# A change to a kernel

A Trainium2 kernel in Tile for eight cores. Each change is traced through the code before it is run; then its result is given, and at the end why.

## The inputs

From the reference program:

~~~python
kernel_name = 'mk_adaln_d1_jaxref_r4_593f93'
~~~

The reference program's inputs, by name, type and shape, before any split over the cores:

~~~text
L0_attn_hidden_states: bfloat16 [4, 512, 512]
L0_attn_q_w: bfloat16 [512, 512]
L0_attn_q_b: bfloat16 [512]
L0_attn_k_w: bfloat16 [512, 512]
L0_attn_k_b: bfloat16 [512]
L0_attn_v_w: bfloat16 [512, 512]
L0_attn_v_b: bfloat16 [512]
L0_attn_o_w: bfloat16 [512, 512]
L0_attn_o_b: bfloat16 [512]
L0_ffn_W1: bfloat16 [2048, 512]
L0_ffn_W2: bfloat16 [512, 2048]
L0_ffn_W3: bfloat16 [2048, 512]
L0_c: bfloat16 [4, 512]
L0_wmod: bfloat16 [512, 3072]
~~~

## The kernel

This version passes the check below.

~~~python
import ml_dtypes
import numpy as np
import concourse.bass as bass
import concourse.tile as tile
from concourse import mybir
from concourse.libnrt import PhysicalAddress, get_dma_mask_from_physical, logical_to_physical_core_id
BF = mybir.dt.bfloat16
F32 = mybir.dt.float32
ACTF = mybir.ActivationFunctionType
OP = mybir.AluOpType
P = 128
ET = mybir.EngineType
ALL = ("core_a", "core_b", "hbm")
def input_shard_spec():
    return {
        "L0_attn_hidden_states": (("core_a", "core_b"), "hbm", None),
        "L0_attn_q_w": (ALL, None),
        "L0_attn_k_w": (ALL, None),
        "L0_attn_v_w": (ALL, None),
        "L0_attn_o_w": (ALL, None),
        "L0_ffn_W1": (ALL, None),
        "L0_ffn_W2": (ALL, None),
        "L0_ffn_W3": (ALL, None),
        "L0_wmod": (None, ALL),
    }
def _hadamard(n):
    h = np.ones((1, 1))
    while h.shape[0] < n:
        h = np.block([[h, h], [h, -h]])
    return h
def _consts():
    c = np.zeros((P, 3 * P), np.float32)
    c[:, 0:P] = np.eye(P)
    c[:, P : 2 * P] = np.kron(np.eye(8), _hadamard(16))
    c[:, 2 * P : 3 * P] = _hadamard(P)
    return c.astype(ml_dtypes.bfloat16)
def kernel(tc: tile.TileContext, ins: dict, outs: list) -> None:
    nc = tc.nc
    with tc.manual_schedule(engines={ET.PE, ET.Activation, ET.DVE, ET.Pool, ET.SP}):
        _body(tc, nc, ins, outs)
def _rank_phys(arm, rank):
    return logical_to_physical_core_id(arm.logical - arm.logical % 8 + rank, arm.node_id_4)
def _route(src, dst, node):
    pa = PhysicalAddress.from_phys(dst, node_id=node)
    return {"pid": pa.pnc, "routing_id": pa.rid, "dma_engine_mask": get_dma_mask_from_physical(src, dst)}
def _body(tc, nc, ins, outs):
    out = outs[0]
    x_in = ins["L0_attn_hidden_states"][:, :, :].flatten_outer_dims()
    cst_d = nc.inline_tensor(_consts(), name="cst")
    groups = [list(range(8))]
    V, S, PE = nc.vector, nc.scalar, nc.tensor
    def after(inst, dep):
        tc.add_manual_dep(
            inst.ins,
            dep.ins.name,
            mybir.DependencyInfo(mybir.DependencyClass.Sync, mybir.DependencyReason.DATA),
            reason="late load",
        )
    with tc.sbuf_pool(name="sb", bufs=1) as sb, tc.psum_pool(name="ps", bufs=1) as ps:
        def T(shape, dt, name):
            return sb.tile(shape, dt, name=name)
        def tp(shape):
            return ps.tile(shape, BF, name="mm", tag="mm", bufs=5)
        def mm(shape):
            return ps.tile(shape, F32, name="mm", tag="mm", bufs=5)
        def res(shape):
            return ps.tile(shape, F32, name="res", tag="res", bufs=3)
        identt = T([P, P], BF, "identt")
        cst = T([P, 2 * P], BF, "cst")
        wk = T([64, 512], BF, "wk")
        wv = T([64, 512], BF, "wv")
        wq = T([64, 512], BF, "wq")
        wo = T([64, 512], BF, "wo")
        w1 = T([P, 2, 512], BF, "w1")
        w3 = T([P, 2, 512], BF, "w3")
        w2 = T([P, 8, P], BF, "w2")
        wm = T([P, 4, 384], BF, "wm")
        xt = T([P, 2, 512], BF, "xt")
        ct = T([4, 512], BF, "ct")
        qb4 = T([4, P], BF, "qb4")
        kbz = T([P, 512], BF, "kbz")
        obz = T([P, 512], BF, "obz")
        vbz = T([P, 512], BF, "vbz")
        tiny = T([1, 2], F32, "tiny")
        bd_r = T([P, 4, 4, 33], BF, "bd_r")
        warm = T([P, 512], BF, "warm")
        V.memset(tiny[:], 0.0)
        V.memset(bd_r[:], 0.0)
        V.memset(warm[:], 0.0)
        V.memset(kbz[:], 0.0)
        V.memset(vbz[:], 0.0)
        V.memset(obz[:], 0.0)
        nc.sync.dma_start(out=identt[:], in_=cst_d[:, 0:P])
        S.dma_start(out=ct[:], in_=ins["L0_c"][:, :])
        nc.gpsimd.dma_start(out=wk[:], in_=ins["L0_attn_k_w"][:, :])
        nc.gpsimd.dma_start(out=wm[:], in_=ins["L0_wmod"][:, :].rearrange("(k p) c -> p k c", p=P))
        nc.sync.dma_start(out=xt[:, 0, :], in_=x_in[0:P, :])
        nc.sync.dma_start(out=xt[:, 1, :], in_=x_in[P : 2 * P, :])
        nc.sync.dma_start(out=wv[:], in_=ins["L0_attn_v_w"][:, :])
        nc.sync.dma_start(out=kbz[0:1, :], in_=ins["L0_attn_k_b"][:].rearrange("(k p) -> k p", k=1))
        nc.sync.dma_start(out=qb4[:], in_=ins["L0_attn_q_b"][:].rearrange("(k p) -> k p", p=P))
        nc.sync.dma_start(out=wq[:], in_=ins["L0_attn_q_w"][:, :])
        nc.sync.dma_start(out=wo[:], in_=ins["L0_attn_o_w"][:, :])
        nc.sync.dma_start(out=vbz[0:1, :], in_=ins["L0_attn_v_b"][:].rearrange("(k p) -> k p", k=1))
        nc.sync.dma_start(out=obz[0:1, :], in_=ins["L0_attn_o_b"][:].rearrange("(k p) -> k p", k=1))
        ident = identt[:]
        bdh = cst[:, 0:P]
        h128 = cst[:, P : 2 * P]
        sel = T([P, P], BF, "sel")
        V.memset(sel[:], 0.0)
        V.memset(sel[0:1, :], 1.0)
        nhalf = T([P, 2], F32, "nhalf")
        V.memset(nhalf[:], -0.5)
        vaug = T([P, 2, 16, 33], BF, "vaug")
        V.memset(vaug[:, :, :, 32:33], 1.0)
        bd_l = T([P, 4, 4, 33], BF, "bd_l")
        V.memset(bd_l[:], 0.0)
        S.activation(tiny[:, 1:2], tiny[:, 0:1], ACTF.Silu)
        batch = V.snap(V.partition_id() // 2)
        wkT_l = T([P, 4, 64], BF, "wkT_l")
        wvT_l = T([P, 4, 64], BF, "wvT_l")
        wqT_l = T([P, 4, 64], BF, "wqT_l")
        woT_l = T([P, 4, 64], BF, "woT_l")
        w13T_l = [[T([P, 4, P], BF, f"w13T_l{a}{w}") for w in range(2)] for a in range(2)]
        w2T_l = T([P, 16, 64], BF, "w2T_l")
        mod_l = T([P, 3, 4], F32, "mod_l")
        ych = [(0, 0, 256), (0, 256, 512), (1, 0, 256), (1, 256, 512)]
        y_l = [T([P, hi - lo], BF, f"y_l{c}") for c, (t, lo, hi) in enumerate(ych)]
        wkT = T([P, 8, 4, 64], BF, "wkT")
        wvT = T([P, 8, 4, 64], BF, "wvT")
        wqT = T([P, 4, 8, 64], BF, "wqT")
        woT = T([P, 8, 4, 64], BF, "woT")
        w13T = [[T([P, 8, 4, P], BF, f"w13T{a}{w}") for w in range(2)] for a in range(2)]
        w2T = T([P, 8, 16, 64], BF, "w2T")
        mod_g = T([P, 8, 3, 4], F32, "mod_g")
        y_g = [T([P, 8, hi - lo], BF, f"y_g{c}") for c, (t, lo, hi) in enumerate(ych)]
        with tc.collective(
            replica_groups=groups,
            shared_outs=[t[:] for t in (wkT, wvT, wqT, woT, *w13T[0], *w13T[1], w2T, mod_g, bd_r, *y_g)],
            sems=15,
        ) as cc:
            sems = iter(cc.sems)
            def gather(dst, src, pat):
                s = next(sems)
                inc = cc.remote_dma_broadcast_einops(dst[:], src, remote_sem=s, repeat=pat)
                cc.wait_inc(s, inc, acquire=[dst[:]])
            def copy(eng, dst, src):
                return (V.tensor_copy if eng == 0 else S.copy)(dst, src)
            def prep4(nat, rows, dst, eng):
                pt = tp([P, 4, rows])
                for i in range(4):
                    PE.transpose(pt[:, i, :], nat[:, i * P : (i + 1) * P], ident[0:rows, 0:rows])
                src = pt[:] if len(dst.shape) == 3 else pt[:].rearrange("p a (w c) -> p w a c", w=2)
                return copy(eng, dst, src)
            def prep_tr(nat):
                pt = tp([P, 4, P])
                for i in range(4):
                    PE.transpose(pt[:, i, :], nat[:, i * P : (i + 1) * P], ident)
                return pt
            def fill(n):
                pf = mm([P, 512])
                for _ in range(n):
                    PE.matmul(pf[:], warm[:, 0:P], warm[:], start=True, stop=True)
            fill(4)
            ksem = next(sems)
            def k_gather(p0):
                return cc.remote_dma_broadcast_einops(wkT[p0 : p0 + 64], wkT_l[p0 : p0 + 64], remote_sem=ksem, repeat="R p a b -> S p R a b")
            st1 = T([P, 2, 6], F32, "st1")
            mv1 = T([P, 2, 2], F32, "mv1")
            rs1 = T([P, 2], F32, "rs1")
            n1 = T([P, 2, 512], BF, "n1")
            def ln_stat(src, t, st, mv, rs):
                V.bn_stats(st[:, t, :], src)
                V.bn_aggr(mv[:, t, :], st[:, t, :])
                V.tensor_scalar(rs[:, t : t + 1], mv[:, t, 1:2], 1e-5, None, OP.add)
                nc.gpsimd.tensor_tensor(rs[:, t : t + 1], rs[:, t : t + 1], nhalf[:, t : t + 1], OP.pow)
            def ln_apply(src, dst, t, mv, rs):
                return V.tensor_scalar(dst[:, t, :], src, mv[:, t, 0:1], rs[:, t : t + 1], OP.subtract, OP.mult)
            sc = T([4, 512], BF, "sc")
            S.activation(sc[:], ct[:], ACTF.Silu)
            S.activation(tiny[:, 1:2], tiny[:, 0:1], ACTF.Exp)
            scT = T([P, 4, 4], BF, "scT")
            pt = tp([P, 4, 4])
            for k in range(4):
                PE.transpose(pt[:, k, :], sc[:, k * P : (k + 1) * P], ident[0:4, 0:4])
            copy(0, scT[:], pt[:])
            prep4(wk, 64, wkT_l[:], 0)
            kinc = k_gather(0)
            fill(2)
            ln_stat(xt[:, 0, :], 0, st1, mv1, rs1)
            pm = mm([P, 3, 4])
            for j in range(3):
                for k in range(4):
                    PE.matmul(pm[:, j, :], wm[:, k, j * P : (j + 1) * P], scT[:, k, :], start=(k == 0), stop=(k == 3))
            copy(1, mod_l[:], pm[:])
            gather(mod_g, mod_l[:], "R p a b -> S p R a b")
            kinc += k_gather(64)
            cc.wait_inc(ksem, kinc, acquire=[wkT[:]])
            prep4(wv, 64, wvT_l[:], 1)
            prep4(wq, 64, wqT_l[:], 1)
            pks = [res([P, 512]) for _ in range(2)]
            for t in range(2):
                PE.matmul(pks[t][:], sel[:], kbz[:], start=True, stop=False)
            ln_stat(xt[:, 1, :], 1, st1, mv1, rs1)
            gather(wvT, wvT_l[:], "R p a b -> S p R a b")
            ln_apply(xt[:, 0, :], n1, 0, mv1, rs1)
            ln_apply(xt[:, 1, :], n1, 1, mv1, rs1)
            gather(wqT, wqT_l[:], "R p a c -> S p a R c")
            mod = T([P, 24], F32, "mod")
            mg = mod_g[:].rearrange("p r j b -> p (r j) b")
            V.tensor_copy(mod[:], mg[:, :, bass.ds(batch, 1)].rearrange("p a b -> p (a b)"))
            modv = mod[:].rearrange("p (c i) -> p c i", c=6)
            sc1 = T([P, 2, 4], F32, "sc1")
            V.tensor_scalar(sc1[:], modv[:, 1:5:3, :], 1.0, None, OP.add)
            def hT_tr(n_, t, nv):
                pts = [tp([P, nv, P]), tp([P, 4 - nv, P])]
                for i in range(4):
                    b_ = i >= nv
                    PE.transpose(pts[b_][:, i - b_ * nv, :], n_[:, t, i * P : (i + 1) * P], ident)
                return [pts[i >= nv][:, i - (i >= nv) * nv, :] for i in range(4)]
            def hT_ev(src, t, nv):
                last = None
                for i in range(4):
                    s, b = sc1[:, 0, i : i + 1], modv[:, 0, i : i + 1]
                    o = hT[:, i, t * P : (t + 1) * P]
                    if i >= nv:
                        last = S.activation(o, src[i], ACTF.Identity, bias=b, scale=s)
                    else:
                        V.tensor_scalar(o, src[i], s, b, OP.mult, OP.add)
                return last
            hT = T([P, 4, 256], BF, "hT")
            h0 = hT_tr(n1, 0, 2)
            fill(1)
            h1 = hT_tr(n1, 1, 3)
            hT_ev(h0, 0, 2)
            hT_ev(h1, 1, 3)
            fill(1)
            prep4(wo, 64, woT_l[:], 0)
            gather(woT, woT_l[:], "R p a c -> S p R a c")
            pt = tp([P, 4])
            PE.transpose(pt[:], qb4[:], ident[0:4, 0:4])
            gsel = T([P, 2, 4], F32, "gsel")
            gabs = T([P, 2, 4], F32, "gabs")
            gcol = T([P, 2, 4], BF, "gcol")
            gm = modv[:, 2:6:3, :]
            V.tensor_scalar(gsel[:], gm, 0.0, 0.5, OP.is_ge, OP.subtract)
            V.scalar_tensor_tensor(gabs[:], gm, -1.0, gm, OP.mult, OP.max)
            V.tensor_scalar(gabs[:], gabs[:], 0.25, 2.0, OP.max, OP.mult)
            V.tensor_tensor(gcol[:], gsel[:], gabs[:], OP.mult)
            qbc = T([P, 3, 4], F32, "qbc")
            V.tensor_scalar(qbc[:, 0, :], pt[:], -1.0, None, OP.mult)
            V.tensor_scalar(qbc[:, 1, :], pt[:], 1.0, None, OP.add)
            V.tensor_copy(qbc[:, 2, :], pt[:])
            gbc = [T([P, 512], BF if n == 0 else F32, f"gbc{n}") for n in range(3)]
            def gate_mm(n, alloc=mm):
                pg = alloc([P, 512])
                for i in range(4):
                    PE.matmul(pg[:, i * P : (i + 1) * P], gcol[:, n, i : i + 1].to_broadcast([P, P]), ident, start=True, stop=True)
                return pg
            kp = T([P, 2, 512], BF, "kp")
            ke = T([P, 2, 512], BF, "ke")
            pv = [mm([P, 512])]
            pqs = {}
            qpT = T([P, 4, 256], BF, "qpT")
            qe = T([P, 4, 256], BF, "qe")
            gob = T([P, 512], BF, "gob")
            wos = T([P, 4, 8, 64], BF, "wos")
            v16 = "p (h e) -> p h e"
            def k_mm(t):
                for i in range(4):
                    PE.matmul(pks[t][:], hT[:, i, t * P : (t + 1) * P], wkT[:, :, i, :], start=False, stop=(i == 3))
            def k_relu(t):
                return S.activation(ke[:, t, :], pks[t][:], ACTF.Relu, scale=-1.0)
            def k_exp(t):
                S.activation(ke[:, t, :], ke[:, t, :], ACTF.Exp, scale=-1.0)
            def k_max(t):
                V.scalar_tensor_tensor(kp[:, t, :], pks[t][:], 1.0, ke[:, t, :], OP.add, OP.max)
            def q_mm(m):
                pq = pqs[m] = mm([P, 256])
                for i in range(4):
                    PE.matmul(pq[:], wqT[:, i, 2 * m : 2 * m + 2, :].rearrange("p r c -> p (r c)"), hT[:, i, :], start=(i == 0), stop=(i == 3))
            def q_relu(m):
                S.activation(qe[:, m, :], pqs[m][:], ACTF.Relu, bias=qbc[:, 0, m : m + 1], scale=-1.0)
            def q_exp(m):
                S.activation(qe[:, m, :], qe[:, m, :], ACTF.Exp, scale=-1.0)
            def q_max(m):
                V.scalar_tensor_tensor(qpT[:, m, :], pqs[m][:], qbc[:, 1, m : m + 1], qe[:, m, :], OP.add, OP.max)
            def wos_scale(i):
                nc.gpsimd.tensor_tensor(wos[:, i], woT[:, :, i, :], gbc[0][:].rearrange("p (r c) -> p r c", c=64), OP.mult)
            def w13_gather(a, w):
                gather(w13T[a][w], w13T_l[a][w][:], "R p a b -> S p R a b")
            k_mm(0)
            late = k_relu(0)
            k_exp(0)
            for dst, src in (
                (w1[:], ins["L0_ffn_W1"][:, :].rearrange("(a p) i -> p a i", p=P)),
                (w3[:], ins["L0_ffn_W3"][:, :].rearrange("(a p) i -> p a i", p=P)),
                (cst[:], cst_d[:, P : 3 * P]),
                (w2[:], ins["L0_ffn_W2"][:, :].flatten().rearrange("(g p f) -> p g f", p=P, f=P)),
            ):
                after(nc.sync.dma_start(out=dst, in_=src), late)
            k_mm(1)
            k_relu(1)
            k_exp(1)
            PE.matmul(pv[0][:], sel[:], vbz[:], start=True, stop=False)
            pg = gate_mm(0, res)
            for i in range(4):
                PE.matmul(pv[0][:], hT[:, i, 0:P], wvT[:, :, i, :], start=False, stop=(i == 3))
            S.copy(vaug[:, 0, :, 0:32], pv[0][:].rearrange(v16, e=32))
            k_max(0)
            V.tensor_copy(gbc[0][:], pg[:])
            k_max(1)
            q_mm(0)
            q_relu(0)
            q_exp(0)
            wos_scale(0)
            for h in range(2):
                hs = slice(256 * h, 256 * h + 256)
                pvh = mm([P, 256])
                PE.matmul(pvh[:], sel[:], vbz[:, hs], start=True, stop=False)
                for i in range(4):
                    PE.matmul(pvh[:], hT[:, i, P : 2 * P], wvT[:, 4 * h : 4 * h + 4, i, :], start=False, stop=(i == 3))
                copy(h, vaug[:, 1, 8 * h : 8 * h + 8, 0:32], pvh[:].rearrange(v16, e=32))
            q_max(0)
            V.tensor_tensor(gob[:], gbc[0][:], obz[:], OP.mult)
            q_mm(1)
            q_relu(1)
            pkv = [res([P, 2, 132]) for _ in range(2)]
            for g in range(4):
                for t in range(2):
                    PE.matmul(pkv[g // 2][:, g % 2, :], kp[:, t, g * P : (g + 1) * P], vaug[:, t, 4 * g : 4 * g + 4, :], start=(t == 0), stop=(t == 1))
            for j in range(4):
                sl = slice(32 * j, 32 * j + 32)
                for hf in range(2):
                    copy(hf, bd_l[sl, j, 2 * hf : 2 * hf + 2, :], pkv[hf][sl, :, 33 * j : 33 * j + 33])
            kvsem = next(sems)
            for arm in tc.SwitchCoreId([ET.Pool], n=256):
                rank = arm.logical % 8
                rt = _route(_rank_phys(arm, rank), _rank_phys(arm, rank ^ 1), arm.node_id_4)
                for j in range(4):
                    sl = slice(32 * j, 32 * j + 32)
                    cc.remote_dma(bd_r[sl, j], bd_l[sl, j], remote_sem=kvsem, **rt)
                cc.wait_inc(kvsem, 4 * rt["dma_engine_mask"].bit_count(), acquire=[bd_r[:]])
            q_mm(2)
            q_mm(3)
            q_exp(1)
            q_relu(2)
            q_exp(2)
            q_max(1)
            V.tensor_scalar(qe[:, 3, :], pqs[3][:], qbc[:, 2, 3:4], 0.0, OP.add, OP.min)
            S.activation(qe[:, 3, :], qe[:, 3, :], ACTF.Exp)
            q_max(2)
            q_max(3)
            wos_scale(1)
            prep4(w1[:, 0, :], P, w13T_l[0][0][:], 1)
            w13_gather(0, 0)
            wos_scale(2)
            wos_scale(3)
            po0 = res([P, 512])
            po1 = [res([P, 256]) for _ in range(2)]
            halves = [(slice(256 * h, 256 * h + 256), slice(4 * h, 4 * h + 4)) for h in range(2)]
            S.activation(tiny[:, 1:2], tiny[:, 0:1], ACTF.Silu)
            at = T([P, 2, 512], BF, "at")
            atT = T([P, 4, 256], BF, "atT")
            zr = T([P, 2, 16], F32, "zr")
            pas = {}
            def attn_mm(t, hf):
                pa = pas[t, hf] = mm([P, 8, 33])
                for g in range(2):
                    gg = 2 * hf + g
                    for b, bd in enumerate((bd_l, bd_r)):
                        PE.matmul(pa[:, 4 * g : 4 * g + 4, :], qpT[:, gg, t * P : (t + 1) * P], bd[:, :, gg, :], start=(b == 0), stop=(b == 1))
            def attn_norm(t, hf):
                pa, z = pas[t, hf], zr[:, t, 8 * hf : 8 * hf + 8]
                V.tensor_scalar(z, pa[:, :, 32], 1e-6, None, OP.add)
                V.reciprocal(z, z)
                V.tensor_tensor(
                    at[:, t, 256 * hf : 256 * hf + 256].rearrange("p (h e) -> p h e", e=32),
                    pa[:, :, 0:32],
                    z.unsqueeze(2).to_broadcast([P, 8, 32]),
                    OP.mult,
                )
            def res_mm(t, h=None):
                p, dsl = (po0, slice(0, 512)) if t == 0 else (po1[h], halves[h][0])
                PE.matmul(p[:], ident, xt[:, t, dsl], start=True, stop=False)
                PE.matmul(p[:], sel[:], gob[:, dsl], start=False, stop=False)
            attn_mm(0, 0)
            attn_mm(1, 0)
            res_mm(0)
            res_mm(1, 0)
            attn_mm(0, 1)
            attn_mm(1, 1)
            res_mm(1, 1)
            for t in range(2):
                for hf in range(2):
                    attn_norm(t, hf)
            pts = [tp([P, 4, P]) for _ in range(2)]
            def at_tr(t):
                for i in range(4):
                    PE.transpose(pts[t][:, i, :], at[:, t, i * P : (i + 1) * P], ident)
                S.copy(atT[:, :, t * P : (t + 1) * P], pts[t][:])
            def o_mm0(rng):
                for i in rng:
                    PE.matmul(po0[:], atT[:, i, 0:P], wos[:, i], start=False, stop=(i == 3))
            u = T([P, 1024], BF, "u")
            at_tr(0)
            prep4(w3[:, 0, :], P, w13T_l[0][1][:], 1)
            w13_gather(0, 1)
            p10 = prep_tr(w1[:, 1, :])
            o_mm0(range(2))
            at_tr(1)
            S.copy(w13T_l[1][0][:], p10[:])
            w13_gather(1, 0)
            o_mm0(range(2, 4))
            for h, (dsl, rsl) in enumerate(halves):
                for i in range(4):
                    PE.matmul(po1[h][:], atT[:, i, P : 2 * P], wos[:, i, rsl, :], start=False, stop=(i == 3))
            pus = [mm([P, 512]) for _ in range(2)]
            for c in range(2):
                for g in range(4):
                    PE.matmul(pus[c][:, g * P : (g + 1) * P], w2[:, 4 * c + g, :], bdh, start=True, stop=True)
            p11 = prep_tr(w3[:, 1, :])
            S.copy(w13T_l[1][1][:], p11[:])
            w13_gather(1, 1)
            for c in range(2):
                copy(1, u[:, 512 * c : 512 * c + 512], pus[c][:])
            for c in range(2):
                pw = mm([P, 32, 16])
                PE.matmul(pw[:], h128, u[:, 512 * c : 512 * c + 512], start=True, stop=True)
                S.mul(w2T_l[:].rearrange("p h d -> p d h")[:, 32 * c : 32 * c + 32, :], pw[:], 2048.0 ** -0.5)
            pg = gate_mm(1)
            n2 = T([P, 2, 512], BF, "n2")
            st2 = T([P, 2, 2, 6], F32, "st2")
            mv2 = T([P, 2, 2], F32, "mv2")
            rs2 = T([P, 2], F32, "rs2")
            nm2 = T([P, 2], F32, "nm2")
            h2T = T([P, 4, 256], BF, "h2T")
            x2g = T([P, 2, 512], BF, "x2g")
            def rstd2(t):
                V.tensor_scalar(rs2[:, t : t + 1], mv2[:, t, 1:2], 1e-5, None, OP.add)
                nc.gpsimd.tensor_tensor(rs2[:, t : t + 1], rs2[:, t : t + 1], nhalf[:, t : t + 1], OP.pow)
            def negmr(t):
                V.scalar_tensor_tensor(nm2[:, t : t + 1], mv2[:, t, 0:1], -1.0, rs2[:, t : t + 1], OP.mult, OP.mult)
            def h2_tr(t, nv):
                pts = [tp([P, nv, P]), tp([P, 4 - nv, P])]
                for i in range(4):
                    b_ = i >= nv
                    PE.transpose(pts[b_][:, i - b_ * nv, :], n2[:, t, i * P : (i + 1) * P], ident)
                return [pts[i >= nv][:, i - (i >= nv) * nv, :] for i in range(4)]
            def h2_ev(src, t, i, eng):
                s, b = sc1[:, 1, i : i + 1], modv[:, 3, i : i + 1]
                o = h2T[:, i, t * P : (t + 1) * P]
                if eng:
                    S.activation(o, src[i], ACTF.Identity, bias=b, scale=s)
                else:
                    V.tensor_scalar(o, src[i], s, b, OP.mult, OP.add)
            V.bn_stats(st2[:, 0, 0, :], po0[:])
            V.bn_aggr(mv2[:, 0, :], st2[:, 0, 0, :])
            rstd2(0)
            for h in range(2):
                V.bn_stats(st2[:, 1, h, :], po1[h][:])
            negmr(0)
            S.activation(n2[:, 0, :], po0[:], ACTF.Identity, bias=nm2[:, 0:1], scale=rs2[:, 0:1])
            V.bn_aggr(mv2[:, 1, :], st2[:, 1])
            rstd2(1)
            V.tensor_copy(gbc[1][:], pg[:])
            fill(2)
            h0 = h2_tr(0, 3)
            negmr(1)
            V.tensor_scalar(n2[:, 1, 0:256], po1[0][:], mv2[:, 1, 0:1], rs2[:, 1:2], OP.subtract, OP.mult)
            S.activation(n2[:, 1, 256:512], po1[1][:], ACTF.Identity, bias=nm2[:, 1:2], scale=rs2[:, 1:2])
            for i in range(4):
                h2_ev(h0, 0, i, i // 3)
            h1 = h2_tr(1, 2)
            for i in range(4):
                h2_ev(h1, 1, i, i // 2)
            gather(w2T, w2T_l[:], "R p a b -> S p R a b")
            hid = T([P, 16, 256], BF, "hid")
            sl_ = [T([P, 256], BF, f"silu{i}") for i in range(3)]
            order = [(a, r) for a in range(2) for r in range(8)]
            def up_mm(pu, a, r, sl):
                for w in range(2):
                    for i in range(4):
                        PE.matmul(pu[:, w, sl], w13T[a][w][:, r, i, :], h2T[:, i, sl], start=(i == 0), stop=(i == 3))
            head = [mm([P, 2, 256]) for _ in range(2)]
            for t in range(2):
                for n in range(2):
                    up_mm(head[n], *order[n], slice(t * P, (t + 1) * P))
            for n, (a, r) in enumerate(order):
                j = 2 * r + a
                if n < 2:
                    pu = head[n]
                else:
                    pu = mm([P, 2, 256])
                    up_mm(pu, a, r, slice(0, 256))
                s = sl_[n % 3]
                S.activation(s[:], pu[:, 0, :], ACTF.Silu)
                V.tensor_tensor(hid[:, j, :], s[:], pu[:, 1, :], OP.mult)
                if n < 8:
                    ps_ = slice(64 * n, 64 * n + 64)
                    V.reciprocal(gbc[2][:, ps_], gbc[1][:, ps_])
                if n == 8:
                    V.tensor_tensor(x2g[:, 0, :], po0[:], gbc[2][:], OP.mult)
                if n in (9, 10):
                    ds_ = halves[n - 9][0]
                    V.tensor_tensor(x2g[:, 1, ds_], po1[n - 9][:], gbc[2][:, ds_], OP.mult)
            for c, (t, lo, hi) in enumerate(ych):
                acc = res([P, hi - lo])
                PE.matmul(acc[:], ident, x2g[:, t, lo:hi], start=True, stop=False)
                for n, (a, r) in enumerate(order):
                    j = 2 * r + a
                    PE.matmul(acc[:], hid[:, j, t * P : (t + 1) * P], w2T[:, lo // 64 : hi // 64, j, :], start=False, stop=(n == 15))
                V.tensor_tensor(y_l[c][:], acc[:], gbc[1][:, lo:hi], OP.mult)
            ysems = [next(sems) for _ in ych]
            for arm in tc.SwitchCoreId([ET.Pool], n=256):
                rank = arm.logical % 8
                src, dst = _rank_phys(arm, rank), _rank_phys(arm, 0)
                for c in range(len(ych)):
                    cc.remote_dma(y_g[c][:, rank, :], y_l[c][:], remote_sem=ysems[c], **_route(src, dst, arm.node_id_4))
                if rank == 0:
                    inc = sum(_route(_rank_phys(arm, r), dst, arm.node_id_4)["dma_engine_mask"].bit_count() for r in range(8))
                    for c in range(len(ych)):
                        cc.wait_inc(ysems[c], inc, acquire=[y_g[c][:]])
        ov = out[:, :, :].flatten_outer_dims().rearrange("(r t p) d -> t p r d", t=2, p=P)
        with tc.If(nc.sync.partition_id() == 0):
          for c, (t, lo, hi) in enumerate(ych):
            nc.sync.dma_start(out=ov[t][:, :, lo:hi], in_=y_g[c][:])
~~~

## The check

Each version is built for the chip and then run in the instruction-level simulator with its race detector on. The run must end, and the outputs must be finite and agree with the reference within bounds. A version can fail by a data race, a semaphore race, a deadlock, NaN or inf, wrong values, a read of memory that it has not written, or a refusal by the build. The simulator fills memory that was never written with NaN and refuses most reads of bytes that still belong to an earlier tile. Tile gives a tile its slot at its first write; tiles of one tag take their slots in the order in which the code first writes them, while other ready work may be reordered; a deadlock over slots is found when the kernel is built.

## Change 1, to the kernel above

~~~diff
--- before.py
+++ after.py
@@ -314,6 +314,7 @@
             q_relu(0)
             q_exp(0)
             wos_scale(0)
+            wos_scale(1)
             for h in range(2):
                 hs = slice(256 * h, 256 * h + 256)
                 pvh = mm([P, 256])
@@ -343,23 +344,22 @@
                 cc.wait_inc(kvsem, 4 * rt["dma_engine_mask"].bit_count(), acquire=[bd_r[:]])
             q_mm(2)
             q_mm(3)
+            pw1 = prep_tr(w1[:, 0, :])
+            V.tensor_scalar(qe[:, 2, :], pqs[2][:], qbc[:, 2, 2:3], 0.0, OP.add, OP.min)
             q_exp(1)
-            q_relu(2)
-            q_exp(2)
+            S.activation(qe[:, 2, :], qe[:, 2, :], ACTF.Exp)
+            q_relu(3)
+            q_exp(3)
             q_max(1)
-            V.tensor_scalar(qe[:, 3, :], pqs[3][:], qbc[:, 2, 3:4], 0.0, OP.add, OP.min)
-            S.activation(qe[:, 3, :], qe[:, 3, :], ACTF.Exp)
             q_max(2)
-            q_max(3)
-            wos_scale(1)
-            prep4(w1[:, 0, :], P, w13T_l[0][0][:], 1)
-            w13_gather(0, 0)
             wos_scale(2)
             wos_scale(3)
             po0 = res([P, 512])
             po1 = [res([P, 256]) for _ in range(2)]
             halves = [(slice(256 * h, 256 * h + 256), slice(4 * h, 4 * h + 4)) for h in range(2)]
-            S.activation(tiny[:, 1:2], tiny[:, 0:1], ACTF.Silu)
+            S.copy(w13T_l[0][0][:], pw1[:])
+            w13_gather(0, 0)
+            S.activation(tiny[:, 1:2], tiny[:, 0:1], ACTF.Sqrt)
             at = T([P, 2, 512], BF, "at")
             atT = T([P, 4, 256], BF, "atT")
             zr = T([P, 2, 16], F32, "zr")
@@ -370,14 +370,18 @@
                     gg = 2 * hf + g
                     for b, bd in enumerate((bd_l, bd_r)):
                         PE.matmul(pa[:, 4 * g : 4 * g + 4, :], qpT[:, gg, t * P : (t + 1) * P], bd[:, :, gg, :], start=(b == 0), stop=(b == 1))
-            def attn_norm(t, hf):
-                pa, z = pas[t, hf], zr[:, t, 8 * hf : 8 * hf + 8]
-                V.tensor_scalar(z, pa[:, :, 32], 1e-6, None, OP.add)
-                V.reciprocal(z, z)
+            def z_of(t, hf):
+                return zr[:, t, 8 * hf : 8 * hf + 8]
+            def z_recip(hf):
+                for t in range(2):
+                    V.tensor_scalar(z_of(t, hf), pas[t, hf][:, :, 32], 1e-6, None, OP.add)
+                for t in range(2):
+                    V.reciprocal(z_of(t, hf), z_of(t, hf))
+            def at_mul(t, hf):
                 V.tensor_tensor(
                     at[:, t, 256 * hf : 256 * hf + 256].rearrange("p (h e) -> p h e", e=32),
-                    pa[:, :, 0:32],
-                    z.unsqueeze(2).to_broadcast([P, 8, 32]),
+                    pas[t, hf][:, :, 0:32],
+                    z_of(t, hf).unsqueeze(2).to_broadcast([P, 8, 32]),
                     OP.mult,
                 )
             def res_mm(t, h=None):
@@ -386,49 +390,47 @@
                 PE.matmul(p[:], sel[:], gob[:, dsl], start=False, stop=False)
             attn_mm(0, 0)
             attn_mm(1, 0)
+            z_recip(0)
+            q_max(3)
             res_mm(0)
             res_mm(1, 0)
             attn_mm(0, 1)
             attn_mm(1, 1)
             res_mm(1, 1)
-            for t in range(2):
-                for hf in range(2):
-                    attn_norm(t, hf)
-            pts = [tp([P, 4, P]) for _ in range(2)]
+            pg = gate_mm(1)
+            at_mul(0, 0)
+            z_recip(1)
+            at_mul(0, 1)
+            at_mul(1, 0)
+            at_mul(1, 1)
             def at_tr(t):
-                for i in range(4):
-                    PE.transpose(pts[t][:, i, :], at[:, t, i * P : (i + 1) * P], ident)
-                S.copy(atT[:, :, t * P : (t + 1) * P], pts[t][:])
+                pt = tp([P, 4, P])
+                for i in range(4):
+                    PE.transpose(pt[:, i, :], at[:, t, i * P : (i + 1) * P], ident)
+                S.copy(atT[:, :, t * P : (t + 1) * P], pt[:])
             def o_mm0(rng):
                 for i in rng:
                     PE.matmul(po0[:], atT[:, i, 0:P], wos[:, i], start=False, stop=(i == 3))
             u = T([P, 1024], BF, "u")
             at_tr(0)
-            prep4(w3[:, 0, :], P, w13T_l[0][1][:], 1)
+            prep4(w3[:, 0, :], P, w13T_l[0][1][:], 0)
             w13_gather(0, 1)
-            p10 = prep_tr(w1[:, 1, :])
-            o_mm0(range(2))
+            V.tensor_copy(gbc[1][:], pg[:])
+            prep4(w1[:, 1, :], P, w13T_l[1][0][:], 0)
+            w13_gather(1, 0)
             at_tr(1)
-            S.copy(w13T_l[1][0][:], p10[:])
-            w13_gather(1, 0)
-            o_mm0(range(2, 4))
-            for h, (dsl, rsl) in enumerate(halves):
-                for i in range(4):
-                    PE.matmul(po1[h][:], atT[:, i, P : 2 * P], wos[:, i, rsl, :], start=False, stop=(i == 3))
+            o_mm0(range(4))
             pus = [mm([P, 512]) for _ in range(2)]
             for c in range(2):
                 for g in range(4):
                     PE.matmul(pus[c][:, g * P : (g + 1) * P], w2[:, 4 * c + g, :], bdh, start=True, stop=True)
+            for h, (dsl, rsl) in enumerate(halves):
+                for i in range(4):
+                    PE.matmul(po1[h][:], atT[:, i, P : 2 * P], wos[:, i, rsl, :], start=False, stop=(i == 3))
             p11 = prep_tr(w3[:, 1, :])
-            S.copy(w13T_l[1][1][:], p11[:])
-            w13_gather(1, 1)
+            pws = [mm([P, 32, 16]) for _ in range(2)]
             for c in range(2):
-                copy(1, u[:, 512 * c : 512 * c + 512], pus[c][:])
-            for c in range(2):
-                pw = mm([P, 32, 16])
-                PE.matmul(pw[:], h128, u[:, 512 * c : 512 * c + 512], start=True, stop=True)
-                S.mul(w2T_l[:].rearrange("p h d -> p d h")[:, 32 * c : 32 * c + 32, :], pw[:], 2048.0 ** -0.5)
-            pg = gate_mm(1)
+                PE.matmul(pws[c][:], h128, u[:, 512 * c : 512 * c + 512], start=True, stop=True)
             n2 = T([P, 2, 512], BF, "n2")
             st2 = T([P, 2, 2, 6], F32, "st2")
             mv2 = T([P, 2, 2], F32, "mv2")
@@ -436,13 +438,18 @@
             nm2 = T([P, 2], F32, "nm2")
             h2T = T([P, 4, 256], BF, "h2T")
             x2g = T([P, 2, 512], BF, "x2g")
-            def rstd2(t):
-                V.tensor_scalar(rs2[:, t : t + 1], mv2[:, t, 1:2], 1e-5, None, OP.add)
-                nc.gpsimd.tensor_tensor(rs2[:, t : t + 1], rs2[:, t : t + 1], nhalf[:, t : t + 1], OP.pow)
+            epsc = T([P, 1], F32, "epsc")
+            nc.gpsimd.memset(epsc[:], 1e-5)
+            def std2(t):
+                S.activation(rs2[:, t : t + 1], mv2[:, t, 1:2], ACTF.Sqrt, bias=epsc[:])
+            def u_copy(c):
+                S.copy(u[:, 512 * c : 512 * c + 512], pus[c][:])
+            def w2_mul(c):
+                S.mul(w2T_l[:].rearrange("p h d -> p d h")[:, 32 * c : 32 * c + 32, :], pws[c][:], 2048.0 ** -0.5)
             def negmr(t):
                 V.scalar_tensor_tensor(nm2[:, t : t + 1], mv2[:, t, 0:1], -1.0, rs2[:, t : t + 1], OP.mult, OP.mult)
             def h2_tr(t, nv):
-                pts = [tp([P, nv, P]), tp([P, 4 - nv, P])]
+                pts = [tp([P, n, P]) for n in (nv, 4 - nv) if n]
                 for i in range(4):
                     b_ = i >= nv
                     PE.transpose(pts[b_][:, i - b_ * nv, :], n2[:, t, i * P : (i + 1) * P], ident)
@@ -456,25 +463,29 @@
                     V.tensor_scalar(o, src[i], s, b, OP.mult, OP.add)
             V.bn_stats(st2[:, 0, 0, :], po0[:])
             V.bn_aggr(mv2[:, 0, :], st2[:, 0, 0, :])
-            rstd2(0)
+            u_copy(0)
+            std2(0)
+            u_copy(1)
+            V.reciprocal(rs2[:, 0:1], rs2[:, 0:1])
+            negmr(0)
+            S.activation(n2[:, 0, :], po0[:], ACTF.Identity, bias=nm2[:, 0:1], scale=rs2[:, 0:1])
             for h in range(2):
                 V.bn_stats(st2[:, 1, h, :], po1[h][:])
-            negmr(0)
-            S.activation(n2[:, 0, :], po0[:], ACTF.Identity, bias=nm2[:, 0:1], scale=rs2[:, 0:1])
             V.bn_aggr(mv2[:, 1, :], st2[:, 1])
-            rstd2(1)
-            V.tensor_copy(gbc[1][:], pg[:])
-            fill(2)
-            h0 = h2_tr(0, 3)
-            negmr(1)
-            V.tensor_scalar(n2[:, 1, 0:256], po1[0][:], mv2[:, 1, 0:1], rs2[:, 1:2], OP.subtract, OP.mult)
-            S.activation(n2[:, 1, 256:512], po1[1][:], ACTF.Identity, bias=nm2[:, 1:2], scale=rs2[:, 1:2])
+            std2(1)
+            w2_mul(0)
+            V.tensor_copy(w13T_l[1][1][:], p11[:])
+            V.reciprocal(rs2[:, 1:2], rs2[:, 1:2])
+            w13_gather(1, 1)
+            h0 = h2_tr(0, 2)
             for i in range(4):
-                h2_ev(h0, 0, i, i // 3)
-            h1 = h2_tr(1, 2)
-            for i in range(4):
-                h2_ev(h1, 1, i, i // 2)
+                h2_ev(h0, 0, i, i // 2)
+            for h in range(2):
+                hs = halves[h][0]
+                V.tensor_scalar(n2[:, 1, hs], po1[h][:], mv2[:, 1, 0:1], rs2[:, 1:2], OP.subtract, OP.mult)
+            w2_mul(1)
             gather(w2T, w2T_l[:], "R p a b -> S p R a b")
+            S.activation(tiny[:, 1:2], tiny[:, 0:1], ACTF.Silu)
             hid = T([P, 16, 256], BF, "hid")
             sl_ = [T([P, 256], BF, f"silu{i}") for i in range(3)]
             order = [(a, r) for a in range(2) for r in range(8)]
@@ -482,13 +493,19 @@
                 for w in range(2):
                     for i in range(4):
                         PE.matmul(pu[:, w, sl], w13T[a][w][:, r, i, :], h2T[:, i, sl], start=(i == 0), stop=(i == 3))
-            head = [mm([P, 2, 256]) for _ in range(2)]
-            for t in range(2):
-                for n in range(2):
-                    up_mm(head[n], *order[n], slice(t * P, (t + 1) * P))
+            head = [mm([P, 2, 256])]
+            up_mm(head[0], *order[0], slice(0, P))
+            h1 = h2_tr(1, 4)
+            for i in range(4):
+                h2_ev(h1, 1, i, 0)
+            for n in (1, 2):
+                head.append(mm([P, 2, 256]))
+                up_mm(head[n], *order[n], slice(0, P))
+            for n in range(3):
+                up_mm(head[n], *order[n], slice(P, 2 * P))
             for n, (a, r) in enumerate(order):
                 j = 2 * r + a
-                if n < 2:
+                if n < 3:
                     pu = head[n]
                 else:
                     pu = mm([P, 2, 256])
~~~

### Trace

1. The hunks, in order.
- a: `wos_scale(1)` moves up, after `wos_scale(0)` (Pool; `wos`, `woT`, `gbc[0]`).
- b: `pw1 = prep_tr(w1[:, 0, :])` after `q_mm(3)` (tag "mm"). Chunks 2 and 3 of the query swap their min/exp and relu/exp paths. `q_max(3)` moves later. The copy to `w13T_l[0][0]` becomes a separate `S.copy`, apart from its transposes. The dummy Silu becomes Sqrt.
- c: `attn_norm` splits into `z_of`, `z_recip` and `at_mul`.
- d: `z_recip(0)` and `q_max(3)` after two `attn_mm`; `gate_mm(1)` moves up; `at_tr` allocates its own tile; two `prep4` copies move to VectorE.
- e: `pus` now precedes the `po1` matmuls; `pws` matmuls follow `p11`; the `u` copies leave this place.
- f: `epsc`, `std2`, `u_copy` and `w2_mul` are new; `h2_tr` accepts nv=4.
- g: LN2 is reordered, with `u_copy` and `w2_mul` calls inside it; `p11` is copied by VectorE; a Silu dummy is added.
- h: `head` grows to three tiles, with `h2_tr(1, 4)` in between.

2. Hunk a. `wos_scale(1)` reads `woT[:, :, 1, :]`, which the earlier `gather(woT, ...)` covers, and `gbc[0]`, which `V.tensor_copy(gbc[0][:], pg[:])` fills before `wos_scale(0)`. All operands are in SBUF, so Pool may take them. Closed.

3. Hunk b arithmetic. For m=2, `qe` = exp(min(pq + qb, 0)) from `qbc[:, 2, 2:3]`. For m=3, relu(-(pq+qb)) then exp(-that) gives the same function, with `qbc[:, 0, 3:4]`. Both `q_max` calls then add 1+qb and take the max. `qbc` columns 0 to 2 are all written earlier. The values are unchanged.

4. Slots of "mm" (5), taken conservatively as tile k waiting for tile k-5. Numbering from `pvh`: 1 pvh0, 2 pvh1, 3 pq1, 4 pq2, 5 pq3, 6 pw1, 7 pa(0,0), 8 pa(1,0), 9 pa(0,1), 10 pa(1,1), 11 pg, 12 at_tr(0), 13 w3 prep, 14 w1 prep, 15 at_tr(1), 16 pus0, 17 pus1, 18 p11, 19 pws0, 20 pws1, 21 and 22 h0, 23 head0, 24 h1, 25 head1, 26 head2, 27 the first loop `pu`.

5. Does late `q_max(3)` lock tile 10? Tile 10 needs tile 5's readers, `q_relu(3)` and `q_max(3)`. On VectorE, `q_max(3)` sits behind `z_recip(0)`, which needs tiles 7 and 8. Those read `qpT` chunks 0 and 1 only (gg = 0, 1), written by `q_max(0)` and `q_max(1)`. Chunks 2 and 3 are first read by `attn_mm(0, 1)`, traced after `q_max(3)`. No cycle.

6. Other slot waits. Tile 11 waits for `S.copy(w13T_l[0][0][:], pw1[:])`, traced earlier. Tile 12 waits for `at_mul(0, 0)`; 13 for `at_mul(1, 0)`; 14 for `at_mul(0, 1)`; 15 for `at_mul(1, 1)`; 16 for `V.tensor_copy(gbc[1][:], pg[:])`; 17 for the copy in `at_tr(0)`; 18 and 19 for VectorE prep copies; 20 for the copy in `at_tr(1)`. Every one precedes its dependent in the trace. Tag "res" keeps the order po0, po1[0], po1[1]. No lock up to tile 20.

7. Hunks c and d data. `z_recip(hf)` writes `zr` for both t before each `at_mul` of that hf: `at_mul(0, 0)` follows `z_recip(0)`, the other hf=1 reads follow `z_recip(1)`. `at_tr(0)` follows both t=0 multiplies, and `at_tr(1)` both t=1 ones. Closed by those call orders.

8. Hunk e: who writes `u` before `PE.matmul(pws[c][:], h128, u[:, 512 * c : 512 * c + 512], start=True, stop=True)`? The name is created by `u = T([P, 1024], BF, "u")`, with no memset. The removed line `copy(1, u[:, 512 * c : 512 * c + 512], pus[c][:])` was its only writer and stood before the matmul. The new writer is in `u_copy`: `S.copy(u[:, 512 * c : 512 * c + 512], pus[c][:])`. Its definition comes after the `pws` loop, and its calls `u_copy(0)` and `u_copy(1)` come later still, after `V.bn_aggr(mv2[:, 0, :], ...)`.

9. Could dependence tracking restore the intended order? Dependencies are taken from the access history as instructions are traced. At the `pws` matmul for c=0, `u[:, 0:512]` has no earlier write, so no read-after-write edge exists. When `u_copy(0)` is traced, the matmul is an earlier reader, so the edge points the other way: the copy waits for the matmul. PE is also under `tc.manual_schedule`, so its stream holds the matmul before `h2_tr(0, 2)`. For c=1 the same holds with columns 512 to 1023.

10. Does some other line fill those bytes? `u` is its own name in the `sb` pool, used nowhere before. It holds 1024 bf16, or 2048 bytes per partition, never written. The matmul's moving operand is therefore unwritten memory on every core and every schedule. Its slot is given only at the first write, `u_copy(0)`, which makes the earlier read a read of a tile not yet written. If the read itself were let through, NaN would enter `pws`, then `w2T_l` through `w2_mul`, then `w2T` and every output.

11. Is it a hang instead? The matmul waits for `h128` and for slots 19 and 20, which step 6 shows are released. `u_copy` waits for the matmul, which never waits for it. No cycle arises from this pair.

12. Hunks f and g. `epsc` is written by `nc.gpsimd.memset` before its use as a bias; Sqrt then `V.reciprocal` gives the reciprocal deviation, and `negmr(0)` follows the reciprocal. `V.tensor_copy(w13T_l[1][1][:], p11[:])` precedes `w13_gather(1, 1)`. Both `w2_mul` calls precede `gather(w2T, ...)`. The 15 semaphores: k, mod, wv, wq, wo, kv, four w13, w2 and four y make 15, in the same sequence as before.

13. Hunk h. With nv=4, `[tp([P, n, P]) for n in (nv, 4 - nv) if n]` gives one tile and `i >= 4` is never true, so index 0 holds. Tiles 21 and 22 wait for the two `u_copy` readers of `pus`, 23 for the VectorE copy of `p11`, 24 and 25 for the `w2_mul` calls, 26 and 27 for the `h2_ev` reads of h0; all are traced earlier. In a head bank the second half's `start=True` clears has_written bits over the bank but not data, as the Trainium skill's PSUM page states, and the first half's groups are already closed. Closed.

14. Weighing. The slots, semaphores and query rewrite hold. The read of `u` before any write is certain on every schedule and comes before any output. The forecast is a read of never-written memory at the first `pws` matmul. NaN reaching the outputs, or a refusal at build because `u` has no slot yet, are the nearer alternatives.

Verdict before the run: it reads memory that it has not written, or goes out of bounds (chance of passing: 3 in 100).

### Result

The version read memory that it had not written, or went out of bounds.

~~~text
concourse.bass_interp.WorkerFailure: Worker process crashed during simulation: 1 (exit code 1), 2 (exit code 1), 4 (exit code 1), 5 (exit code 1), 6 (exit code 1), 7 (exit code 1), 8 (exit code 1)
Worker 1 raised RuntimeError: Attempt to read data for sbuf tensor u_1758 (id: 82) accessed memory that's uninitialized
(The other workers' errors are in this exception's `raised`, and on stderr.)
~~~

## Trying a fix

Steps 8 to 10 of the trace found this fault. Worker 1's "sbuf tensor u_1758 (id: 82)" is the tile `u`, and "uninitialized" is its read by the `pws` matmuls, traced before `u_copy(0)` and `u_copy(1)`. The repair must put both matmuls after those copies.

~~~diff
--- before.py
+++ after.py
@@ -429,7 +429,4 @@
                     PE.matmul(po1[h][:], atT[:, i, P : 2 * P], wos[:, i, rsl, :], start=False, stop=(i == 3))
             p11 = prep_tr(w3[:, 1, :])
-            pws = [mm([P, 32, 16]) for _ in range(2)]
-            for c in range(2):
-                PE.matmul(pws[c][:], h128, u[:, 512 * c : 512 * c + 512], start=True, stop=True)
             n2 = T([P, 2, 512], BF, "n2")
             st2 = T([P, 2, 2, 6], F32, "st2")
@@ -467,4 +464,7 @@
             std2(0)
             u_copy(1)
+            pws = [mm([P, 32, 16]) for _ in range(2)]
+            for c in range(2):
+                PE.matmul(pws[c][:], h128, u[:, 512 * c : 512 * c + 512], start=True, stop=True)
             V.reciprocal(rs2[:, 0:1], rs2[:, 0:1])
             negmr(0)
~~~

Each matmul now reads columns of `u` written by an earlier traced copy, and `w2_mul(0)` still follows both. Tag "mm" keeps its order: `p11`, `pws`, then h0. TensorE waits there only for ScalarE copies and `std2(0)`, whose inputs come from earlier matmuls, so no cycle appears. No tile or semaphore is added. The remaining risk is a fault hidden in the reordered attention, LN2 or `head` code, which the recount did not show. Chance of passing: 88 in 100.

The patched version passed the check.

The run confirms that reading `u` after both copies is enough for the simulator's check; the patched version was not run on a chip. It cures the fault and gives up only the early place of the two matmuls, which is the fault itself. The forecast's "TensorE waits there only for ScalarE copies and `std2(0)`" is false on step 4's conservative count: there tile 19, the first of `pws`, also waits for VectorE's copy of the `w1` prep, tile 14. Just before `w2_mul(0)` would serve too.

## Why change 1 failed

Tile derives dependencies from the access history in traced order, so a reader traced ahead of the first writer gets nothing to wait for, and the later copy becomes a write after that read. Before the change, `copy(1, u[:, 512 * c : 512 * c + 512], pus[c][:])` stood ahead of the Hadamard matmuls and gave them their edge.

A chip would be harmed too: by the code, the matmul would multiply whatever SBUF held, and `w2_mul` would carry it into `w2T_l` and all outputs (not run).

The trace in hindsight. Steps 8 to 10 decided it and hold.

Step 12 holds where it says the semaphores run "in the same sequence as before". The change moves the `w13T[1][1]` gather later in the trace, but it still stands between `w13_gather(1, 0)` and the `w2T` gather, and `w13_gather(0, 0)` still follows `kvsem`.

The first result bears out step 11: the simulation ran, so no build-time slot deadlock came first. Step 14's alternatives, NaN outputs and a build refusal, did not occur. The patched version passed, so no second fault within the check's reach lay behind the read of `u`.

To carry over. When a copy is moved into a helper that is called later, find every reader that is meant to take the copied values and check that it is traced after the call, since Tile takes dependencies from traced order and gives a reader ahead of the first writer nothing to wait for.
